# A change to a kernel

A Trainium2 kernel in raw Bass. Each change is traced through the code before it is run; then its result is given, and at the end why.

## The inputs

From the reference program:

~~~python
kernel_name = 'mk_gnn_ffn_d2_gnn_r16_6e0166'
~~~

The reference program's inputs, by name, type and shape:

~~~text
x: float32 [6250, 256]
src: int32 [100000]
dst: int32 [100000]
edge_attr_64: float32 [100000, 64]
edge_weight: float32 [100000]
L0_gnn_w_self: float32 [256, 256]
L0_gnn_w_neigh: float32 [256, 256]
L0_ffn_sW1: float32 [256, 256]
L0_ffn_sb1: float32 [256]
L0_ffn_sW2: float32 [256, 128]
L0_ffn_sb2: float32 [128]
L0_ffn_sW3: float32 [128, 256]
L0_ffn_sb3: float32 [256]
L0_ffn_eW1: float32 [4, 256, 128]
L0_ffn_eb1: float32 [4, 128]
L0_ffn_eW2: float32 [4, 128, 64]
L0_ffn_eb2: float32 [4, 64]
L0_ffn_eW3: float32 [4, 64, 256]
L0_ffn_eb3: float32 [4, 256]
L0_ffn_gW: float32 [256, 4]
L0_ffn_gb: float32 [4]
L1_gnn_u: float32 [64, 128]
L1_gnn_W1: float32 [448, 512]
L1_gnn_b1: float32 [512]
L1_gnn_W2: float32 [512, 256]
L1_gnn_b2: float32 [256]
L1_ffn_Wg: float32 [8, 256]
L1_ffn_bg: float32 [8]
L1_ffn_W1: float32 [8, 1024, 256]
L1_ffn_b1: float32 [8, 1024]
L1_ffn_W2: float32 [8, 256, 1024]
L1_ffn_b2: float32 [8, 256]
~~~

## The kernel

This version passes the check below. Parts that the changes do not touch are left out, as marked.

~~~python
import concourse.bass as bass
from concourse import mybir
from contextlib import ExitStack
import itertools
import math
P = 128
D = 256
N = 6250
NT = -(-N // P)
NP = NT * P
G = 7
NG = NT // G
E = 100000
RUN = 4
NC = -(-E // (P * RUN)) * RUN
EP = NC * P
PAD_KEY = NP
NB = NT + 1
RUNS = NC // RUN
# ... lines 20 to 32 stand in the diff
IJ = -(-NI4 // P)
AHEAD = 4
COUNT_ITS = 7
FIRST = 96
RANKS = 4
# ... lines 38 to 44 stand in the diff
ITS4 = NL // STEP4
ITS4_FROM = tuple(sum(ITEMS4[:n]) // STEP4 for n in range(len(SEGMENTS)))
assert ITS4 * STEP4 + HALF4 == NL and max(ITEMS4) <= IJ * P
assert COUNT_ITS * SLOTS + 1 == NT + 1
# ... lines 49 to 53 left out
RING = 8
assert NC + P <= 2 * 512
NX = 8
HX = 1024
W = 2 * P
NWIDE = -(-(2 * NP - NX * (W - 1)) // W)
EARLY = 4
NFIRST = -(-(2 * EARLY * G * P - NX * (W - 1)) // W) // 2 * 2
NBLK = (2 * NP - NWIDE * W + NX * (P - 1)) // P
NTAB = NWIDE + 2 + NBLK + 2
SPARE = NBLK + 2 - (2 * NP - NWIDE * W) // P
assert NFIRST >= 4 and NWIDE % 2 == 0 and NBLK % 2 == 1 and SPARE * P >= 2 * W and W == D
CAP = NP + P
ED = D + 1 + NX
# ... lines 68 to 71 left out
i32 = mybir.dt.int32
# ... lines 73 to 79 left out
        self.whole, self.at, self.end = whole, at, end
# ... lines 81 to 91 left out
    def __init__(self, engine, sem, base=0):
        self.engine, self.sem, self.base, self.n = engine, sem, base, 0
    def add(self, instruction):
        self.n += 1
        instruction.then_inc(self.sem, 1)
    def sync(self):
        self.engine.wait_ge(self.sem, self.base + self.n)
# ... lines 99 to 115 left out
def build(nc, a, out):
    ctx = ExitStack()
    def sb(name, shape, dt=f32, scope=None):
        if scope is not None:
            return scope.take(shape, dt)
        return ctx.enter_context(nc.sbuf_tensor(name, shape, dt))
    def sem(name):
        return ctx.enter_context(nc.semaphore(name))
    def dram(name, shape, dt=f32):
        return nc.dram_tensor(name, shape, dt, kind="Internal").ap()
    with ctx:
        xn_d = dram("xn_rows", [NP, D])
        edges_d = dram("sorted_edges", [EP, ER])
        item_d = dram("item_rows", [2, NL], i32)
        xd_d = dram("dispatched", [NX * CAP + SPARE * P, ED])
        degrees_d = dram("degrees_moved", [NB, P])
        hx_d = dram("hidden_parts", [NG * P, 4 * G * P])
        psum = ctx.enter_context(nc.psum_tensor("psum", [P, 8, 512], f32))
        ident = sb("ident", [P, P])
        iota_r = sb("iota_r", [P, P])
        upper = sb("upper", [P, P])
        ones = sb("ones", [P, P])
        xr = sb("xr", [P, NT, D])
        rstd = sb("rstd", [P, NT])
        nmr = sb("nmr", [P, NT])
        sd = sb("sd", [P, G])
        eps = sb("eps", [P, 1])
        acc = sb("acc", [P, NB, D], f32)
# ... lines 144 to 146 left out
        pos_i = sb("pos_i", [P, NC], i32, early)
        front = sb("front", [P, 5 * NC], f32, early)
        stage = front[:, 0:2 * SC * ER].rearrange("p (h c f) -> p h c f", h=2, c=SC)
        assert 2 * SC * ER <= 5 * NC
# ... lines 151 to 161 stand in the diff
        s_xn = [sem(f"xn_ready{h}") for h in range(len(XN_PARTS))]
        s_xst = [sem(f"xn_stored{h}") for h in range(2)]
        s_cum = sem("counts_ready")
# ... lines 165 to 172 stand in the diff
        s_row = sem("rows_ready")
        s_rst = sem("item_tables_moved")
        s_xdz = sem("dispatch_zeroed")
        s_turn = sem("turns")
        def alone(engine):
            engine.sem_inc(s_turn, 1)
        def banks(first, width):
            return psum[:, first:first + -(-width // 512), :].rearrange("p b n -> p (b n)")[:, 0:width]
        def top_two(own, gt, g1, rev, n, k0=0, k1=G):
# ... lines 182 to 196 left out
        def two_weights(own, g1, k0=0, k1=G):
# ... lines 198 to 204 left out
        ph = Room(arena, early.at, ARENA)
        if True:
            it_src = sb("it_src", [P, NC], i32, ph)
# ... lines 208 to 217 stand in the diff
            row4_i = sb("row4_i", [1, 2, NL], i32, ph)
            iota_i = sb("iota_i", [P, P], i32, ph)
            dst_i = front[:, 0 * NC:1 * NC].bitcast(i32)
            src_i = front[:, 1 * NC:2 * NC].bitcast(i32)
            dst_f = sb("dst_f", [P, NC], f32, ph)
            src_f = front[:, 2 * NC:3 * NC]
            junk = front[:, 3 * NC:4 * NC]
            junk2 = front[:, 4 * NC:5 * NC]
            thr = sb("thr", [P, NB], f32, ph)
            thr_h = sb("thr_h", [P, NB], f32, ph)
# ... lines 228 to 230 left out
            cum = sb("cum", [P, 1 + len(SEGMENTS), NB + 1], f32, ph)
# ... lines 232 to 234 left out
            up_i = sb("up_i", [P, NB + 1], i32, ph)
            c0_i = sb("c0_i", [P, NB + 1], i32, ph)
            c1_i = sb("c1_i", [P, NB + 1], i32, ph)
            ni = sb("ni", [P, NB], f32, ph)
# ... lines 239 to 246 left out
            sev_i = sb("sev_i", [P, IJ], i32, ph)
            sev_q = sb("sev_q", [P, IJ], i32, ph)
            base = sb("base", [P, len(SEGMENTS), NRANK], f32, ph)
            bnum = sb("bnum", [P, NRANK], f32, ph)
# ... lines 251 to 260 stand in the diff
            def bank(u):
                return u if u < RING - 2 else u - AHEAD
            def evicted(u):
                return u + 1 + AHEAD if bank(u) in (RING - 2 - AHEAD, RING - 1 - AHEAD) else u + 1
# ... lines 265 to 267 left out
            s_gat = [sem(f"l0_gathered{u}") for u in range(SLOTS)]
            s_got = sem("l0_runs_weighted")
            s_idx = sem("l0_indices_ready")
            s_rank = sem("ranked")
            s_cnt2 = sem("upper_counts")
# ... lines 273 to 292 stand in the diff
                    sp.wait_ge(s_row, 2)
                    sp.dma_start(item_d.unsqueeze(0), row4_i[:, :, :]).then_inc(s_rst, 16)
                    sp.wait_ge(s_rst, 16)
                @block.gpsimd
                def _(pool):
# ... lines 298 to 304 left out
                    own.add(pool.iota(zero[:, D:D + 1].bitcast(i32), pattern=[[0, 1]], base=NP, channel_multiplier=1))
                    own.add(pool.iota(bnum_i[:, :], pattern=[[1, NRANK]], base=0, channel_multiplier=0))
                    own.sync()
                    own.add(pool.affine_select(out=ident[:, :], in_=ident[:, :], compare_op=ALU.not_equal,
# ... lines 309 to 323 stand in the diff
                        for u in range(SLOTS):
                            if u in (0, IDX_PARTS[1]):
                                pool.wait_ge(s_idx, it * 2 + (u > 0) + 1)
                                alone(pool)
                            if u >= 2 or not first:
                                pool.wait_ge(s_gat[(u - 2) % SLOTS], it * (16 * RUN) + (16 * RUN if u >= 2 else 0))
# ... lines 330 to 344 left out
                    for c in range(BEGUN):
# ... lines 346 to 348 left out
                        pool.indirect_dma_start(
                            out=edges_d, out_offset=bass.IndirectOffsetOnAxis(ap=pos_i[:, c:c + 1], axis=0),
# ... lines 351 to 388 stand in the diff
                        for n, (c0, c1) in enumerate(SEGMENTS):
# ... lines 390 to 398 stand in the diff
                        for c in range(RUN):
                            row = rows[:, u * RUN + c, :]
                            last = nc.scalar.activation(row, row, ACT.Copy, scale=w_c[:, ds((it * SLOTS + u) * RUN + c, 1)])
# ... lines 402 to 415 left out
                    act.wait_ge(s_xdz, 32)
                @block.vector
                def _(dve):
                    own = Chain(dve, s_own)
# ... lines 420 to 426 stand in the diff
                    own.add(nc.vector.tensor_copy(bnum[:, :], bnum_i[:, :]))
                    own.add(nc.vector.memset(cum[:, :, 0:1], 0.0))
                    own.add(nc.vector.memset(base[:, :, :], 0.0))
# ... lines 430 to 455 stand in the diff
                        own.sync()
                        for k in range(G):
# ... lines 458 to 486 stand in the diff
                        own.add(nc.vector.tensor_scalar(c1_i[:, :], up_i[:, :], shift, None, ALU.arith_shift_right))
                        own.sync()
                        own.add(nc.vector.tensor_tensor(ni[:, :], c1_i[:, 1:NB + 1], c0_i[:, 0:NB], ALU.subtract))
# ... lines 490 to 495 stand in the diff
                        own.add(nc.vector.tensor_tensor(geq[:, :, :], iend[:, 0:NT].unsqueeze(1).to_broadcast([P, IJ, NT]),
                                                        item_f[:, :].unsqueeze(2).to_broadcast([P, IJ, NT]), ALU.is_le))
                        own.sync()
                        own.add(nc.vector.tensor_tensor(dif[:, :], dif[:, :], c0_i[:, 0:NB], ALU.add))
                        own.add(nc.vector.tensor_reduce(tab[:, 0, :], geq[:, :, :], AX.X, ALU.add))
                        own.sync()
                        own.add(nc.vector.tensor_tensor(ddif[:, :], dif[:, 1:NB], dif[:, 0:NT], ALU.subtract))
                        own.sync()
                        own.add(nc.vector.tensor_tensor(prod[:, :, :], geq[:, :, :],
                                                        ddif[:, :].unsqueeze(1).to_broadcast([P, IJ, NT]), ALU.mult))
                        own.sync()
                        own.add(nc.vector.tensor_reduce(tab[:, 1, :], prod[:, :, :], AX.X, ALU.add))
                        own.sync()
                        own.add(nc.vector.tensor_tensor(tab[:, 1, :], tab[:, 1, :], item_f[:, :], ALU.add))
# ... lines 510 to 524 stand in the diff
                    own.sync()
                    own.add(nc.vector.tensor_scalar(sev_q[:, :], sev_i[:, :], 16, None, ALU.arith_shift_right))
# ... lines 527 to 537 left out
                    dve.sem_inc(s_tab, 1)
                    dve.wait_ge(s_tabT, 1)
                    own.add(nc.vector.tensor_scalar(tile_b0[:, 0:NI4], psum[:, 7, 0:NI4], float(P), None, ALU.mult))
                    for n in range(2):
                        own.add(nc.vector.tensor_copy(row_i[:, 2 * n:2 * n + 2, 0:NI4], psum[0:1, n, :].rearrange("p (k i) -> p k i", k=2)))
# ... lines 543 to 548 stand in the diff
                    own.sync()
                    def table(row, at):
# ... lines 551 to 553 left out
                    def onehots(i, u, run):
                        dve.wait_ge(s_mm, i + 1)
                        nc.vector.scalar_tensor_tensor(
                            hot[:, u, :, :], iota_p.unsqueeze(1).to_broadcast([P, RUN, P]), tile_b0[:, ds(i, 1)],
                            dst_c[:, ds((run - 1) * RUN, RUN)].unsqueeze(2).to_broadcast([P, RUN, P]), ALU.add, ALU.is_equal).then_inc(s_hot, 1)
                    def products(first, half):
                        tiles = table(0, first + half * AHEAD)
                        runs = table(1, first + half * AHEAD + AHEAD)
                        for k in range(AHEAD):
                            u = half * AHEAD + k
                            onehots(first + u + AHEAD, (u + AHEAD) % RING, runs[k])
                            dve.wait_ge(s_mm, first + u + RING + 1)
                            dve.wait_ge(s_acc, first + u + RING)
                            there = acc[:, ds(tiles[k], 1), :].squeeze(1)
                            nc.vector.tensor_tensor(there, there, psum[:, bank(u), 0:D], ALU.add).then_inc(s_acc, 1)
# ... lines 569 to 574 stand in the diff
                    dve.wait_ge(s_acc, RING + FIRST)
                    dve.wait_ge(s_cnt2, NB + 1)
                    for n, (c0, c1) in enumerate(SEGMENTS):
# ... lines 578 to 582 left out
                    dve.sem_inc(s_cum, 1)
                    dve.wait_ge(s_off, 2)
                    for n, (c0, c1) in enumerate(SEGMENTS):
                        own.add(nc.vector.tensor_copy(starts[:, :], psum[:, 0, n * P:n * P + NB + 1]))
                        own.sync()
# ... lines 588 to 594 stand in the diff
                        own.add(nc.vector.tensor_copy(row4_i[:, :, i0:i1], psum[0:1, 2 + n, :].rearrange("p (k i) -> p k i", k=2)[:, :, 0:i1 - i0]))
                        own.sync()
                    dve.sem_inc(s_row, 1)
                    dve.sem_inc(s_rank, 1)
                    with dve.Fori(FIRST // RING, UNTIL // RING) as it:
                        def ranks(r):
# ... lines 601 to 610 left out
                            nc.vector.copy_predicated(pos[:, :], mask.bitcast(i32), rank[:, :]).then_inc(s_rank, 1)
# ... lines 612 to 619 left out
                    with dve.Fori(UNTIL // RING, NI_A // RING) as it:
                        for half in range(2):
                            products(it * RING, half)
# ... lines 623 to 643 stand in the diff
                                at = (n * IJ + j) * P
                                last = nc.tensor.matmul(psum[0:1, bank, at:at + P], tab[:, k, j:j + 1], ident[:, :], start=True, stop=True)
# ... lines 646 to 652 left out
                    def products(it):
                        for half in range(2):
# ... lines 655 to 658 left out
                            for k in range(AHEAD):
                                u = half * AHEAD + k
                                pe.wait_ge(s_hot, it * RING + u + 1)
                                pe.wait_ge(s_acc, it * RING + evicted(u))
# ... lines 663 to 670 left out
                    pe.wait_ge(s_cum, 2)
# ... lines 672 to 674 left out
                    last.then_inc(s_off, 1)
# ... lines 676 to 694 left out
        if True:
# ... lines 696 to 721 left out
            g1 = {n: sb("g1_" + n, [P, G], f32, ph3) for n in ("m", "s", "r", "v1", "k1", "v2", "k2", "d", "x", "t", "w1", "w2")}
# ... lines 723 to 731 left out
            def columns(c):
                return slice(CHAINS[c][0] * P, (CHAINS[c][-1] + 1) * P)
# ... lines 734 to 824 left out
            with nc.Block() as block:
                @block.sync
                def _(sp):
# ... lines 828 to 845 left out
                    ):
                        with nc.allow_non_contiguous_dma(reason="a few hundred biases"):
                            sp.dma_start(dst, src).then_inc(s_w3, 16)
# ... lines 849 to 857 left out
                    with nc.allow_non_contiguous_dma(reason="a few hundred biases"):
# ... lines 859 to 867 left out
                        ):
                            sp.dma_start(dst, src).then_inc(s_w3, 16)
                    sp.dma_start(hx5[:, :, :].rearrange("p m n -> p (m n)"), hx_d[0:P, :]).then_inc(s_hx, 16)
                    sp.wait_ge(s_add, RING + NL)
                    sp.dma_start(degrees_d.unsqueeze(0), aggT[EA:EA + 1, :, :]).then_inc(s_deg_in, 16)
# ... lines 873 to 876 left out
                def _(pool):
# ... lines 878 to 899 left out
                    for turn in range(TURNS):
                        pool.wait_ge(s_sca[turn], 16 * EACH * PER_TURN * (NC // SC // 2))
# ... lines 902 to 904 left out
                    for g in range(NG):
                        x = xr[:, g * G:(g + 1) * G, :]
                        pool.tensor_tensor(x, x, gb2[:, :].unsqueeze(1).to_broadcast([P, G, D]), ALU.add).then_inc(s_c5, 1)
                @block.scalar
                def _(act):
                    act.wait_ge(s_w3, 16 * 18)
                    act.wait_ge(s_c3, 7)
                    def xn_rows(c, g):
# ... lines 913 to 915 left out
                        for k in CHAINS[c]:
                            t = g * G + k
                            nc.scalar.activation(xs[:, k, :], xr[:, t, :], ACT.Identity,
                                                 bias=nmr[:, t:t + 1], scale=rstd[:, t:t + 1]).then_inc(s_xs, 1)
# ... lines 920 to 927 left out
                    def deviation3(c, g):
                        act.wait_ge(s_v3, nth(c, g) + 1)
                        nc.scalar.activation(ln["sd"][:, span(c)], ln["mv"][:, span(c), 1], ACT.Sqrt, bias=eps[:, :]).then_inc(s_sd3, 1)
                    def ffn_rows(c, g):
# ... lines 932 to 934 left out
                        for k in CHAINS[c]:
                            last = nc.scalar.activation(yr[:, k, :], xr[:, g * G + k, :], ACT.Identity,
                                                        bias=ln["nmr"][:, k:k + 1], scale=ln["rstd"][:, k:k + 1])
                        last.then_inc(s_y, 1)
                    def ffn(c, g):
# ... lines 940 to 944 left out
                        for m in range(6):
                            if m == 5:
                                act.wait_ge(s_df, nth(c, g) + 1)
                                nc.scalar.activation(g1["x"][:, span(c)], g1["d"][:, span(c)], ACT.Exp).then_inc(s_ex2, 1)
                            act.wait_ge(s_h1, nth(c, g) * 6 + m + 1)
                            nc.scalar.activation(h1[:, m, columns(c)], psum[:, 4 * c + m % 3, 0:w], ACT.Relu, bias=b1[:, m:m + 1]).then_inc(s_h1c, 1)
                        for m in range(3):
                            act.wait_ge(s_h2, nth(c, g) * 3 + m + 1)
                            nc.scalar.activation(h2[:, m, columns(c)], psum[:, 4 * c + m, 0:w], ACT.Relu, bias=b2[:, m:m + 1]).then_inc(s_h2c, 1)
# ... lines 954 to 956 left out
                    def first_rows(c, g):
                        act.wait_ge(s_ln6, nth(c, g) + 1)
                        act.wait_ge(s_t2, 2 * nth(c, g) + 2)
                        for k in CHAINS[c]:
                            last = nc.scalar.activation(yr[:, k, :], xr[:, g * G + k, :], ACT.Identity,
                                                        bias=ln["nmr"][:, k:k + 1], scale=ln["rstd"][:, k:k + 1])
# ... lines 963 to 1033 left out
                def _(pe):
                    pe.wait_ge(s_w3, 16 * 18)
                    pe.wait_ge(s_c3, 7)
                    def gnn(c, g, ahead=False):
                        n = len(CHAINS[c])
                        def transposes(i):
# ... lines 1040 to 1043 left out
                            for j in range(4):
                                rows = xs[:, k, j * P:(j + 1) * P] if j < 2 else acc[:, g * G + k, (j - 2) * P:(j - 1) * P]
# ... lines 1046 to 1203 left out
                        nc.vector.scalar_tensor_tensor(ln["nmr"][:, span(c)], ln["mv"][:, span(c), 0], -1.0, ln["rstd"][:, span(c)],
                                                       ALU.mult, ALU.mult).then_inc(signal, 1)
# ... lines 1206 to 1327 left out
                    def add(it, u, tile):
                        dve.wait_ge(s_prd, STEP4 + it * STEP4 + u + 1)
                        dve.wait_ge(s_add, RING + it * STEP4 + u)
                        there = aggT[:, ds(tile, 1), :].squeeze(1)
                        nc.vector.tensor_tensor(there, there, psum[0:EA + 1, bank4(u), 0:P], ALU.add).then_inc(s_add, 1)
# ... lines 1333 to 1361 left out
        if True:
# ... lines 1363 to 1410 left out
            NARROW = NWIDE + 2
            LAST = NX * CAP + (SPARE - 1) * P
# ... lines 1413 to 1427 left out
            with nc.Block() as block:
# ... lines 1429 to 1577 left out
                def _(act):
# ... lines 1579 to 1587 left out
                    def hidden(g):
                        for q in range(8):
                            m, (c0, c1) = q % 4, HALVES[q // 4]
                            act.wait_ge(s_hadd, g * 8 + q + 1)
                            nc.scalar.activation(h5[:, m, c0:c1], h5[:, m, c0:c1], ACT.Relu,
                                                 bias=hbias[:, m:m + 1]).then_inc(s_hc5, 1)
                    def gate_rows(g):
# ... lines 1595 to 1597 left out
                        for k in range(G):
                            nc.scalar.activation(xs6[:, g % 3, k, 0:D], xr[:, ds(g * G + k, 1), :].squeeze(1), ACT.Identity,
                                                 bias=ln6["nmr"][:, k:k + 1], scale=ln6["rstd"][:, k:k + 1]).then_inc(s_y6, 1)
# ... lines 1601 to 1632 left out
                    def wide_relu(j, e, m):
                        act.wait_ge(s_const, 1)
                        act.wait_ge(s_m1, j * M + m + 2)
                        for i in range(2):
                            nc.scalar.activation(wide_hT[:, m + i, :], psum[:, 1 + m // 2, i * W:(i + 1) * W], ACT.Relu,
                                                 bias=fb1[:, ds(e, 1), m + i]).then_inc(s_hta, 1)
                    def wide_weigh(j, u, e):
                        act.wait_ge(s_meta, j + 1)
                        for h in range(2):
                            act.wait_ge(s_const, 1)
                            act.wait_ge(s_yb, j * 2 + h + 2)
                            nc.scalar.activation(wide_y[:, u, h, :], wide_y[:, u, h, :], ACT.Copy,
                                                 scale=wide_meta[:, u, h, ds(e + 1, 1)]).then_inc(s_yw, 1)
# ... lines 1646 to 1661 left out
                    def narrow(j, u):
                        e = act.value_load(etab[0:1, ds(j + NARROW, 1)], min_val=0, max_val=NX - 1)
                        for m in (0, 4):
                            act.wait_ge(s_const, 1)
                            act.wait_ge(s_m1, j * M + m + 2 + M * NWIDE)
                            for i in range(2):
                                nc.scalar.activation(hT[:, m + i, :], psum[:, 1 + m // 2, i * P:(i + 1) * P], ACT.Relu,
                                                     bias=fb1[:, ds(e, 1), m + i]).then_inc(s_hta, 1)
# ... lines 1670 to 1678 left out
                def _(pe):
# ... lines 1680 to 1814 left out
                    def rows(j, u, e):
# ... lines 1816 to 1834 left out
                def _(dve):
# ... lines 1836 to 1842 left out
                    def node_columns(g):
                        for n, (c0, c1) in enumerate(HALVES):
                            dve.wait_ge(s_t5, PHASES * 2 + g * 2 + n + 1)
                            mean = aggT[0:EA, ds(g * G + c0 // P, (c1 - c0) // P), :]
                            nc.vector.tensor_tensor(mean, mean, psum[0:EA, n, 0:c1 - c0].rearrange("p (k n) -> p k n", n=P), ALU.mult).then_inc(s_tc5, 1)
                    def add_parts(g):
                        dve.wait_ge(s_hx, g * 16 + 16)
                        for q in range(8):
                            m, (c0, c1) = q % 4, HALVES[q // 4]
                            dve.wait_ge(s_h5, PHASES * 4 + g * 8 + q + 1)
                            nc.vector.tensor_tensor(h5[:, m, c0:c1], psum[:, 4 + q % 4, 0:c1 - c0], hx5[:, m, c0:c1], ALU.add).then_inc(s_hadd, 1)
# ... lines 1854 to 1867 left out
                    def deviations(g):
# ... lines 1869 to 1875 left out
                        nc.vector.scalar_tensor_tensor(ln6["nmr"][:, :], ln6["mv"][:, :, 0], -1.0, ln6["rstd"][:, :],
                                                       ALU.mult, ALU.mult).then_inc(s_ln6, 1)
                    def gates(g):
                        dve.wait_ge(s_lg6, g + 1)
                        nc.vector.tensor_tensor(gt5["g"][:, :, :], psum[:, 7 if g == NG - 1 else 2, 0:NX * G].rearrange("p (k e) -> p k e", e=NX),
                                                fbg[:, :].unsqueeze(1).to_broadcast([P, G, NX]), ALU.add).then_inc(s_gl6, 1)
                        dve.wait_ge(s_gl6, g + 2)
                        top_two(own, gt5, g5, rev5, NX)
                        nc.vector.tensor_tensor(g5["d"][:, :], g5["v2"][:, :], g5["v1"][:, :], ALU.subtract).then_inc(s_df6, 1)
# ... lines 1885 to 1939 left out
                    def places_of(a0, a1):
# ... lines 1941 to 1944 left out
                        dve.sem_inc(s_tab, 1)
# ... lines 1946 to 1960 left out
                    def fillers():
                        nc.vector.memset(zero8[:, 0:D], 0.0).then_inc(s_n7, 1)
                        nc.vector.memset(zero8[:, D + 1:ED], 0.0).then_inc(s_n7, 1)
# ... lines 1964 to 1970 left out
                    def other_tables():
                        b0, c0 = NFIRST, NWIDE + 2
# ... lines 1973 to 2065 left out
                    def columns(j, u):
                        dve.wait_ge(s_xt, j + 1 + TURNED)
                        if not isinstance(j, int):
                            dve.wait_ge(s_meta, j - 1 + TURNED)
                        nc.vector.tensor_copy(early[:, u, :], xb[:, u, D:ED])
                        nc.vector.tensor_copy(xbT[:, u, :, :].rearrange("p c n -> p (c n)"), psum[:, 0, 0:2 * P]).then_inc(s_xc, 1)
                    columns(0, 0)
                    def narrow(j, u, more=True):
# ... lines 2074 to 2083 left out
                        nc.vector.tensor_tensor(yb[:, u, :], psum[:, 5 + u, 0:D], fb2[:, ds(e, 1), :].squeeze(1), ALU.add).then_inc(s_yb, 1)
# ... lines 2085 to 2088 left out
def kernel(**inputs):
    import numpy as _np
    import concourse.bacc as _bacc
    from concourse import mybir as _mybir
# ... lines 2093 to 2102 stand in the diff
        "w_neigh": given["L0_gnn_w_neigh"].transpose(1, 0),
        "f_Wg": given["L1_ffn_Wg"].transpose(1, 0),
        "f_W1": given["L1_ffn_W1"].transpose(0, 2, 1),
# ... lines 2106 to 2123 left out
~~~

## The check

Each version is built for the chip and then run in the instruction-level simulator with its race detector on. The run must end, and the outputs must be finite and agree with the reference within bounds. A version can fail by a data race, a semaphore race, a deadlock, NaN or inf, wrong values, a read of memory that it has not written, or a refusal by the build. The simulator fills memory that was never written with NaN and refuses most reads of bytes that still belong to an earlier tile. The race detector takes semaphore waits and drains, with what follows from them, as order. Queue order serves between TensorE's matmuls and transposes, except in the row-tile case below; on another engine it does not order a compute instruction's write after an earlier compute instruction's read, whatever the distance. It also counts as data races, when nothing orders them, two engines on one PSUM bank and 32-partition quadrant, reads included; two matmuls from different row tiles of one tiling mode into one bank and quadrant; and two Pool instructions in which different Q7 cores both read or both write the same 16 partitions, the cores being counted from each operand's start partition. A wait on an engine's compute instruction covers its earlier compute instructions. Most reads of SBUF or PSUM bytes last written under another tensor's name are refused, padding included.

## Change 1, to the kernel above

~~~diff
--- before.py
+++ after.py
@@ -20,13 +20,11 @@
 SLOTS = 7
 ITS = RUNS // SLOTS
 assert ITS * SLOTS == RUNS
-QC = 112
-QJ = NC // QC
-COL_PARTS = ((0, 4), (4, QJ))
+EQ = 98
+EJ = RUNS // EQ
+XN_BUFFERS = SLOTS * RUN // G
 IDX_PARTS = (0, 3, SLOTS)
-HALF_B = 25
-X_PARTS = ((0, 1), (1, 3), (3, NG))
-assert QC * QJ == NC
+assert EQ * EJ == RUNS and XN_BUFFERS == 4
 STEP4 = 16
 HALF4 = 4
 NI4 = -(-(-(-E // (P * RUN)) + NT - 1) // STEP4) * STEP4
@@ -38,7 +36,7 @@
 UNTIL = 200
 NI_A = 248
 assert NI_A % 8 == 0 and FIRST % 8 == 0 and UNTIL % 8 == 0
-assert RUNS + NT - 1 <= NI_A <= NI4
+assert RUNS + NB - 1 <= NI_A <= NI4
 SEGMENTS = ((0, 448), (448, 672), (672, NC))
 ITEMS4 = tuple((c1 - c0) // RUN + NT - 1 for c0, c1 in SEGMENTS)
 NL = sum(ITEMS4)
@@ -151,11 +149,11 @@
         s_att = [sem(f"attributes_loaded{h}") for h in range(2)]
         s_sca = [sem(f"scattered{turn}") for turn in range(TURNS)]
         s_const = sem("constants")
-        s_x = [sem(f"x_loaded{g}") for g in range(len(X_PARTS))]
+        s_x = [sem(f"x_loaded{g}") for g in range(NG)]
         s_dst = sem("dst_loaded")
         s_src = sem("src_loaded")
         s_own = sem("vector_own")
-        s_sgn = sem("source_counts")
+        s_end = sem("run_ends_loaded")
         s_var = sem("variance_ready")
         s_sd = sem("deviation_ready")
         s_ln = sem("rstd_ready")
@@ -165,8 +163,6 @@
         s_off = sem("offsets_in_psum")
         s_cols = sem("source_rows_loaded")
         s_cols2 = sem("edge_rows_loaded")
-        s_ef = sem("edge_rows_as_floats")
-        s_et = sem("edge_rows_transposed")
         s_ec = sem("edge_columns_ready")
         s_tab = sem("tables_ready")
         s_tabT = sem("tables_in_rows")
@@ -208,10 +204,10 @@
             dst_c = sb("dst_c", [P, NC], f32, ph)
             w_c = sb("w_c", [P, NC], f32, ph)
             rows = sb("rows", [P, SLOTS * RUN, D], f32, ph)
-            shared = sb("shared", [P, 5 * QJ * P], f32, ph)
-            hot = shared[:, 0:RING * RUN * P].rearrange("p (u c n) -> p u c n", u=RING, c=RUN)
-            raw_f = shared[0:QC, 0:3 * QJ * P].rearrange("p (n j e) -> p n j e", n=3, j=QJ)
-            raw_i = shared[0:QC, 3 * QJ * P:5 * QJ * P].bitcast(i32).rearrange("p (n j e) -> p n j e", n=2, j=QJ)
+            hot = sb("hot", [P, RING, RUN, P], f32, ph)
+            ends_i = sb("ends_i", [EQ, 2 * EJ], i32, ph)
+            ends_f = sb("ends_f", [EQ, 2 * EJ], f32, ph)
+            below = sb("below", [EQ, 2 * EJ, NB], f32, ph)
             idx = sb("idx", [P, SLOTS * RUN], i32, ph)
             tile_b0 = sb("tile_b0", [P, NI4 + AHEAD], f32, ph)
             row_i = sb("row_i", [1, 4, NI4 + AHEAD], i32, ph)
@@ -251,10 +247,13 @@
             bnum_i = sb("bnum_i", [P, NRANK], i32, ph)
             stats = sb("stats", [P, G, 6], f32, ph)
             mv = sb("mv", [P, G, 2], f32, ph)
-            xn_st = sb("xn_st", [P, G, D], f32, ph)
+            def xn_st(g, k0, k1):
+                return rows[:, g % XN_BUFFERS * G + k0:g % XN_BUFFERS * G + k1, :]
+            src_c = dst_f[:, :].bitcast(i32)
+            src_t = junk[:, :].bitcast(i32)
+            src_p = junk2[:, :]
             zero = sb("zero", [P, ED], f32, ph)
             kb = sb("kb", [P, NC], f32, ph)
-            halves = [j[:, :].bitcast(bf16).rearrange("p (h c) -> p h c", h=2) for j in (junk, junk2)]
             kept = psum[:, RING - 2:RING, :].rearrange("p b n -> p (b n)")
             mask, iota_p = kept[:, 0:NC], kept[:, NC:NC + P]
             rank, pos = dst_f, sb("pos", [P, NC], f32, ph)
@@ -273,20 +272,23 @@
             with nc.Block() as block:
                 @block.sync
                 def _(sp):
-                    sp.dma_start(dst_i[:, :], a["dst"].rearrange("(p c) -> p c", p=P)).then_inc(s_dst, 16)
-                    sp.dma_start(raw_i[:, 0, :, :], a["src"].rearrange("(j q e) -> q j e", q=QC, e=P)).then_inc(s_cols, 16)
-                    for n, (g0, g1) in enumerate(X_PARTS):
-                        sp.dma_start(xr[:, g0 * G:g1 * G, :],
-                                     a["x"][g0 * G * P:g1 * G * P, :].rearrange("(t p) d -> p t d", p=P)).then_inc(s_x[n], 16)
-                    sp.dma_start(raw_i[:, 1, :, :], a["dst"].rearrange("(j q e) -> q j e", q=QC, e=P)).then_inc(s_cols2, 16)
-                    sp.dma_start(raw_f[:, 2, :, :], a["w"].rearrange("(j q e) -> q j e", q=QC, e=P)).then_inc(s_cols2, 16)
+                    sp.dma_start(ends_i[:, :], a["dst_ends"]).then_inc(s_end, 16)
+                    def load_x(g):
+                        sp.dma_start(xr[:, g * G:(g + 1) * G, :], a["x"][:, g * G:(g + 1) * G, :]).then_inc(s_x[g], 16)
+                    load_x(0)
+                    load_x(1)
+                    sp.dma_start(src_c, a["src_c"]).then_inc(s_cols, 16)
+                    for g in range(2, NG):
+                        load_x(g)
+                    sp.dma_start(dst_i[:, :], a["dst_c"]).then_inc(s_dst, 16)
+                    sp.dma_start(w_c[:, :], a["w_c"]).then_inc(s_cols2, 16)
                     sp.dma_start(src_i[:, :], a["src"].rearrange("(p c) -> p c", p=P)).then_inc(s_src, 16)
+                    stored = xn_d.rearrange("(p t) d -> p t d", p=P)
                     for g in range(NG):
                         for h, tiles in enumerate(XN_PARTS):
                             sp.wait_ge(s_xn[h], (g + 1) * len(tiles))
-                            first = (g * G + tiles[0]) * P
-                            sp.dma_start(xn_d[first:first + len(tiles) * P, :].rearrange("(t p) d -> p t d", p=P),
-                                         xn_st[:, tiles[0]:tiles[-1] + 1, :]).then_inc(s_xst[h], 16)
+                            sp.dma_start(stored[:, g * G + tiles[0]:g * G + tiles[-1] + 1, :],
+                                         xn_st(g, tiles[0], tiles[-1] + 1)).then_inc(s_xst[h], 16)
                     sp.wait_ge(s_rank, 1)
                     for h in range(2):
                         sp.dma_start(stage[:, h, :, :], a["attr"].rearrange("(p c) f -> p c f", p=P)[:, h * SC:(h + 1) * SC, :]).then_inc(s_att[h], 16)
@@ -309,15 +311,15 @@
                                                fill=1.0, base=0, pattern=[[-1, P]], channel_multiplier=1))
                     own.add(pool.affine_select(out=upper[:, :], in_=ones[:, :], compare_op=ALU.is_gt,
                                                fill=0.0, base=0, pattern=[[1, P]], channel_multiplier=-1))
-                    own.add(pool.memset(acc[:, :, :], 0.0))
                     for g in range(NG):
                         pool.wait_ge(s_ln, g + 1)
-                        if g > 0:
-                            pool.wait_ge(s_xst[1], 16 * g)
+                        if g >= XN_BUFFERS:
+                            pool.wait_ge(s_xst[1], 16 * (g - XN_BUFFERS + 1))
                         for k in XN_PARTS[1]:
                             t = g * G + k
-                            pool.tensor_scalar(xn_st[:, k, :], xr[:, t, :], rstd[:, t:t + 1], nmr[:, t:t + 1],
+                            pool.tensor_scalar(xn_st(g, k, k + 1).squeeze(1), xr[:, t, :], rstd[:, t:t + 1], nmr[:, t:t + 1],
                                                ALU.mult, ALU.add).then_inc(s_xn[1], 1)
+                        own.add(pool.memset(acc[:, g * G:NB if g == NG - 1 else (g + 1) * G, :], 0.0))
                     for h in range(2):
                         pool.wait_ge(s_xst[h], 16 * NG)
                     def gathers(it, first):
@@ -351,38 +353,33 @@
                             in_=stage[:, 0, c, :], in_offset=None).then_inc(s_sca[batch % TURNS], 16)
                 @block.scalar
                 def _(act):
-                    act.wait_ge(s_own, 2)
-                    act.wait_ge(s_const, 7)
-                    act.dma_start(xd_d[NX * CAP:NX * CAP + SPARE * P, :].rearrange("(r p) d -> p r d", p=P),
-                                  zero[:, :].unsqueeze(1).to_broadcast([P, SPARE, ED])).then_inc(s_xdz, 16)
-                    act.dma_start(out["y"][NP:NP + P, :], zero[:, 0:D]).then_inc(s_xdz, 16)
                     def deviation(g):
                         act.wait_ge(s_var, g + 1)
                         nc.scalar.activation(sd[:, :], mv[:, :, 1], ACT.Sqrt, bias=eps[:, :]).then_inc(s_sd, 1)
                     def normalised(g):
                         act.wait_ge(s_ln, g + 1)
-                        if g > 0:
-                            act.wait_ge(s_xst[0], 16 * g)
+                        if g >= XN_BUFFERS:
+                            act.wait_ge(s_xst[0], 16 * (g - XN_BUFFERS + 1))
                         for k in XN_PARTS[0]:
                             t = g * G + k
-                            nc.scalar.activation(xn_st[:, k, :], xr[:, t, :], ACT.Identity,
+                            nc.scalar.activation(xn_st(g, k, k + 1).squeeze(1), xr[:, t, :], ACT.Identity,
                                                  bias=nmr[:, t:t + 1], scale=rstd[:, t:t + 1]).then_inc(s_xn[0], 1)
                     deviation(0)
                     for g in range(NG - 1):
                         deviation(g + 1)
                         normalised(g)
                     normalised(NG - 1)
-                    act.wait_ge(s_ec, 2)
+                    act.wait_ge(s_ec, 1)
                     def indices(part, first):
                         c0, c1 = IDX_PARTS[part] * RUN, IDX_PARTS[part + 1] * RUN
                         nc.scalar.activation(idx[:, c0:c1], it_src[:, ds(first + c0, c1 - c0)], ACT.Copy).then_inc(s_idx, 1)
                     for part in range(2):
                         indices(part, 0)
-                    act.wait_ge(s_sgn, 1)
-                    for b in range(HALF_B, NB):
-                        act.wait_ge(s_sgn, max(b - HALF_B, 1))
-                        nc.scalar.activation(halves[1][:, b % 2, :], dst_f[:, :], ACT.Sign, scale=-1.0, bias=thr_h[:, b:b + 1],
-                                             accum_out=cum[:, 0, b + 1:b + 2]).then_inc(s_sgn, 1)
+                    act.wait_ge(s_own, 2)
+                    act.wait_ge(s_const, 7)
+                    act.dma_start(xd_d[NX * CAP:NX * CAP + SPARE * P, :].rearrange("(r p) d -> p r d", p=P),
+                                  zero[:, :].unsqueeze(1).to_broadcast([P, SPARE, ED])).then_inc(s_xdz, 16)
+                    act.dma_start(out["y"][NP:NP + P, :], zero[:, 0:D]).then_inc(s_xdz, 16)
                     def source_count(b):
                         act.wait_ge(s_const, 1)
                         act.wait_ge(s_cnt2, b + 1)
@@ -390,9 +387,8 @@
                             last = nc.scalar.activation(junk2[:, c0:c1], src_f[:, c0:c1], ACT.Sign, scale=-1.0, bias=thr_h[:, ds(b, 1)],
                                                         accum_out=cum[:, 1 + n, ds(b + 1, 1)])
                         last.then_inc(s_cnt2, 1)
-                    act.wait_ge(s_sgn, NB - HALF_B + 1)
                     source_count(0)
-                    act.wait_ge(s_ec, 6)
+                    act.wait_ge(s_cols2, 16)
                     def weigh(it, u):
                         act.wait_ge(s_const, 1)
                         act.wait_ge(s_gat[u], it * (16 * RUN) + 16 * RUN)
@@ -420,7 +416,7 @@
                     dve.sem_inc(s_acc, RING)
                     own.add(nc.vector.memset(zero[:, 0:D], 0.0))
                     own.add(nc.vector.memset(zero[:, D + 1:ED], 0.0))
-                    dve.wait_ge(s_const, 11)
+                    dve.wait_ge(s_const, 8)
                     own.add(nc.vector.tensor_copy(iota_r[:, :], iota_i[:, :]))
                     own.add(nc.vector.tensor_copy(thr[:, :], thr_i[:, 1:NB + 1]))
                     own.add(nc.vector.tensor_copy(item_f[:, :], item_i[:, :]))
@@ -430,26 +426,16 @@
                     own.add(nc.vector.memset(pos[:, :], 0.0))
                     own.add(nc.vector.memset(row_i[:, :, NI4:NI4 + AHEAD], 1))
                     own.add(nc.vector.memset(tile_b0[:, NI4:NI4 + AHEAD], 0.0))
+                    own.add(nc.vector.memset(c0_i[:, 0:1], 0))
+                    own.add(nc.vector.memset(c1_i[:, 0:1], 0))
                     own.add(nc.vector.tensor_scalar(thr_h[:, :], thr_i[:, 1:NB + 1], -0.5, None, ALU.add))
-                    dve.wait_ge(s_dst, 16)
-                    own.add(nc.vector.tensor_copy(dst_f[:, :], dst_i[:, :]))
-                    dve.wait_ge(s_cols, 16)
-                    nc.vector.tensor_copy(raw_f[:, 0, :, :], raw_i[:, 0, :, :]).then_inc(s_ef, 1)
+                    dve.wait_ge(s_end, 16)
+                    own.add(nc.vector.tensor_copy(ends_f[:, :], ends_i[:, :]))
                     own.sync()
-                    dve.sem_inc(s_sgn, 1)
-                    def columns(n, to):
-                        for h, (j0, j1) in enumerate(COL_PARTS):
-                            dve.wait_ge(s_et, 2 * n + h + 1)
-                            here = psum[:, 2 * n + h, 0:(j1 - j0) * QC]
-                            if n == 0:
-                                last = nc.vector.tensor_scalar(to[:, j0 * QC:j1 * QC], here, float(NP - 1), None, ALU.min)
-                            else:
-                                last = nc.vector.tensor_copy(to[:, j0 * QC:j1 * QC], here)
-                            last.then_inc(s_ec, 1)
+                    nc.vector.tensor_tensor(below[:, :, :], ends_f[:, :].unsqueeze(2).to_broadcast([EQ, 2 * EJ, NB]),
+                                            thr[0:EQ, :].unsqueeze(1).to_broadcast([EQ, 2 * EJ, NB]), ALU.is_lt).then_inc(s_cum, 1)
                     for g in range(NG):
-                        for n, (g0, g1) in enumerate(X_PARTS):
-                            if g == g0:
-                                dve.wait_ge(s_x[n], 16)
+                        dve.wait_ge(s_x[g], 16)
                         own.sync()
                         for k in range(G):
                             own.add(nc.vector.bn_stats(stats[:, k, :], xr[:, g * G + k, :]))
@@ -458,29 +444,29 @@
                             own.add(nc.vector.bn_aggr(mv[:, k, :], stats[:, k, :]))
                         own.sync()
                         dve.sem_inc(s_var, 1)
-                        if g == 0:
-                            columns(0, it_src)
+                        if g == 3:
+                            dve.wait_ge(s_cols, 16)
+                            own.add(nc.vector.tensor_scalar(src_t, src_c, 7, None, ALU.arith_shift_right))
+                            own.sync()
+                            own.add(nc.vector.scalar_tensor_tensor(src_p, src_t, -float(P), src_c, ALU.mult, ALU.add))
+                            own.sync()
+                            nc.vector.scalar_tensor_tensor(it_src[:, :], src_p, float(NT), src_t, ALU.mult, ALU.add).then_inc(s_ec, 1)
                         dve.wait_ge(s_sd, g + 1)
                         own.add(nc.vector.reciprocal(rstd[:, g * G:(g + 1) * G], sd[:, :]))
                         own.sync()
                         nc.vector.scalar_tensor_tensor(nmr[:, g * G:(g + 1) * G], mv[:, :, 0], -1.0, rstd[:, g * G:(g + 1) * G],
                                                        ALU.mult, ALU.mult).then_inc(s_ln, 1)
                         dve.wait_ge(s_ln, g + 1)
-                    dve.wait_ge(s_cols2, 32)
-                    nc.vector.tensor_copy(raw_f[:, 1, :, :], raw_i[:, 1, :, :]).then_inc(s_ef, 1)
-                    dve.wait_ge(s_src, 16)
-                    nc.vector.tensor_copy(src_f[:, :], src_i[:, :]).then_inc(s_cnt2, 1)
-                    for b in range(HALF_B):
-                        if b >= 2:
-                            dve.wait_ge(s_own, own.n - 1)
-                        own.add(nc.vector.tensor_scalar(halves[0][:, b % 2, :], dst_f[:, :], thr[:, b:b + 1], None,
-                                                        ALU.is_lt, ALU.add, accum_out=cum[:, 0, b + 1:b + 2]))
-                    columns(1, dst_c)
-                    columns(2, w_c)
-                    def item_tables(runs_per_item, first, end):
-                        shift = runs_per_item.bit_length() - 1
+                    dve.wait_ge(s_off, 1)
+                    own.add(nc.vector.tensor_copy(c0_i[:, 1:NB + 1], psum[:, 6, NB:2 * NB]))
+                    own.add(nc.vector.tensor_copy(c1_i[:, 1:NB + 1], psum[:, 6, 0:NB]))
+                    own.sync()
+                    own.add(nc.vector.tensor_tensor(ni[:, :], c1_i[:, 1:NB + 1], c0_i[:, 0:NB], ALU.subtract))
+                    own.sync()
+                    def runs_of_tiles(edges_per_run):
+                        shift = edges_per_run.bit_length() - 1
                         own.add(nc.vector.tensor_copy(st_i[:, :], starts[:, :]))
-                        own.add(nc.vector.tensor_scalar(up_i[:, :], starts[:, :], float(runs_per_item - 1), None, ALU.add))
+                        own.add(nc.vector.tensor_scalar(up_i[:, :], starts[:, :], float(edges_per_run - 1), None, ALU.add))
                         own.add(nc.vector.tensor_tensor(nz[:, :], starts[:, 1:NB + 1], starts[:, 0:NB], ALU.is_gt))
                         own.sync()
                         own.add(nc.vector.tensor_scalar(c0_i[:, :], st_i[:, :], shift, None, ALU.arith_shift_right))
@@ -490,6 +476,7 @@
                         own.sync()
                         own.add(nc.vector.tensor_tensor(ni[:, :], ni[:, :], nz[:, :], ALU.mult))
                         own.sync()
+                    def item_tables(first, end):
                         own.add(nc.vector.tensor_tensor_scan(iend[:, :], ni[:, :], ni[:, :], 0.0, ALU.add, ALU.bypass))
                         own.sync()
                         own.add(nc.vector.tensor_tensor(dif[:, :], ni[:, :], iend[:, :], ALU.subtract))
@@ -510,15 +497,7 @@
                         own.sync()
                         own.add(nc.vector.tensor_scalar(tab[:, 1, :], tab[:, 1, :], float(first), float(end - 1), ALU.add, ALU.min))
                         own.sync()
-                    dve.wait_ge(s_sgn, NB - HALF_B + 1)
-                    upper_half = cum[:, 0, HALF_B + 1:NB + 1]
-                    own.add(nc.vector.tensor_scalar(upper_half, upper_half, float(NC), 0.5, ALU.add, ALU.mult))
-                    own.sync()
-                    dve.sem_inc(s_cum, 1)
-                    dve.wait_ge(s_off, 1)
-                    own.add(nc.vector.tensor_copy(starts[:, :], psum[:, 6, 0:NB + 1]))
-                    own.sync()
-                    item_tables(P * RUN, 0, RUNS)
+                    item_tables(0, RUNS)
                     own.add(nc.vector.tensor_scalar(sev_i[:, :], tab[:, 1, :], 9363.0, None, ALU.mult))
                     own.add(nc.vector.tensor_tensor(upto[:, :, :], item_f[:, :].unsqueeze(2).to_broadcast([P, IJ, NB]),
                                                     c0_i[:, 0:NB].unsqueeze(1).to_broadcast([P, IJ, NB]), ALU.subtract))
@@ -543,6 +522,11 @@
                     own.sync()
                     dve.sem_inc(s_row, 1)
                     own.add(nc.vector.tensor_copy(iota_p, iota_r[:, :]))
+                    dve.wait_ge(s_dst, 16)
+                    own.add(nc.vector.tensor_copy(dst_c[:, :], dst_i[:, :]))
+                    dve.wait_ge(s_src, 16)
+                    nc.vector.tensor_copy(src_f[:, :], src_i[:, :]).then_inc(s_cnt2, 1)
+                    own.sync()
                     own.add(nc.vector.tensor_scalar(dst_i[:, :], src_i[:, :], 7, None, ALU.arith_shift_right))
                     own.sync()
                     own.add(nc.vector.tensor_copy(kb[:, :], dst_i[:, :]))
@@ -569,6 +553,7 @@
                     runs = table(1, 0)
                     for u in range(AHEAD):
                         onehots(u, u, runs[u])
+                    dve.wait_ge(s_const, 10 + NG)
                     with dve.Fori(0, FIRST // RING) as it:
                         for half in range(2):
                             products(it * RING, half)
@@ -588,7 +573,8 @@
                         own.add(nc.vector.tensor_tensor(base[:, n, 0:NB], psum[:, 1, n * P:n * P + NB], starts[:, 0:NB], ALU.add))
                         own.sync()
                         own.add(nc.vector.tensor_scalar(base[:, n, 0:NB], base[:, n, 0:NB], float(c0 * P - 1), None, ALU.add))
-                        item_tables(P * RUN, c0 // RUN, c1 // RUN)
+                        runs_of_tiles(P * RUN)
+                        item_tables(c0 // RUN, c1 // RUN)
                         dve.sem_inc(s_tab, 1)
                         dve.wait_ge(s_tabT, 2 + n)
                         i0, i1 = sum(ITEMS4[:n]), sum(ITEMS4[:n + 1])
@@ -623,21 +609,12 @@
                 @block.tensor
                 def _(pe):
                     pe.sem_inc(s_mm, RING)
-                    pe.wait_ge(s_const, 11)
-                    def columns(n):
-                        for h, (j0, j1) in enumerate(COL_PARTS):
-                            for j in range(j0, j1):
-                                last = nc.tensor.transpose(psum[:, 2 * n + h, (j - j0) * QC:(j - j0 + 1) * QC], raw_f[:, n, j, :], ident[0:QC, 0:QC])
-                            last.then_inc(s_et, 1)
-                    pe.wait_ge(s_ef, 1)
-                    columns(0)
-                    pe.wait_ge(s_cols2, 32)
-                    pe.wait_ge(s_ef, 2)
-                    columns(1)
-                    columns(2)
+                    pe.wait_ge(s_const, 10)
                     pe.wait_ge(s_cum, 1)
-                    nc.tensor.matmul(psum[:, 6, 0:NB + 1], ones[:, :], cum[:, 0, :], start=True, stop=True).then_inc(s_off, 1)
-                    pe.wait_ge(s_ec, 6)
+                    for j in range(EJ):
+                        last = nc.tensor.matmul(psum[:, 6, 0:2 * NB], ones[0:EQ, :], below[:, :, :].rearrange("p (k j) b -> p j k b", j=EJ)[:, j, :, :],
+                                                start=j == 0, stop=j == EJ - 1)
+                    last.then_inc(s_off, 1)
                     def in_rows(bank, kinds):
                         for n, k in enumerate(kinds):
                             for j in range(IJ):
@@ -2093,10 +2070,13 @@
     from concourse.bass_utils import run_bass_kernel_spmd as _run
     given = {name: _np.asarray(v) for name, v in inputs.items()}
     arrays = {
-        "x": _np.pad(given["x"], ((0, NP - N), (0, 0))),
+        "x": _np.pad(given["x"], ((0, NP - N), (0, 0))).reshape(NT, P, D).transpose(1, 0, 2),
         "src": _np.pad(given["src"], (0, EP - E), constant_values=PAD_KEY),
-        "dst": _np.pad(given["dst"], (0, EP - E), constant_values=PAD_KEY),
-        "w": _np.pad(given["edge_weight"], (0, EP - E)),
+        "src_c": _np.pad(given["src"], (0, EP - E), constant_values=PAD_KEY).reshape(NC, P).transpose(1, 0),
+        "dst_c": _np.pad(given["dst"], (0, EP - E), constant_values=PAD_KEY).reshape(NC, P).transpose(1, 0),
+        "dst_ends": _np.pad(given["dst"], (0, EP - E), constant_values=PAD_KEY).reshape(EJ, EQ, P * RUN)[:, :, ::P * RUN - 1]
+                    .transpose(1, 2, 0).reshape(EQ, 2 * EJ),
+        "w_c": _np.pad(given["edge_weight"], (0, EP - E)).reshape(NC, P).transpose(1, 0),
         "attr": _np.concatenate([_np.pad(given["edge_attr_64"], ((0, EP - E), (0, 0))), _np.ones((EP, 1), _np.float32),
                                  _np.pad(given["src"], (0, EP - E), constant_values=PAD_KEY).astype(_np.int32).view(_np.float32)[:, None]], axis=1),
         "w_self": given["L0_gnn_w_self"].transpose(1, 0),
~~~

### Trace

1. The hunks in order.
 - Constants: EQ=98, EJ=2, XN_BUFFERS=4. NC=784, RUNS=196, NT=49, NB=50, NG=7, G=7. The item bound becomes RUNS+NB-1.
 - Semaphores: s_x becomes one per group, s_end is added, and s_sgn, s_ef and s_et go.
 - Buffers: `shared` is split into `hot`, `ends_i`, `ends_f` and `below`. `xn_st` becomes a function giving four windows of `rows`. src_c, src_t and src_p alias dst_f, junk and junk2.
 - SP: new loads, and stores of xn in "(p t) d" order, on s_xst[h].
 - Pool: the acc memset is split into NG parts. The xn wait becomes `16 * (g - XN_BUFFERS + 1)`.
 - ACT: the zero DMAs move later, `normalised` gets the same new wait, and the Sign counts over `dst_f` go.
 - DVE: `below`, index arithmetic, c0_i/c1_i from PSUM bank 6, item_tables split, dst_c copied from dst_i.
 - PE: the transposes go, and two accumulating matmuls go into bank 6.
 - Host: new array layouts.

2. Run counts. `dst_ends` is [EJ, EQ, 512] with step 511, so it keeps elements 0 and 511 of each run. After transpose(1,2,0) the columns are (k j), k=0 for first keys. PE sums over 98 partitions and j=0,1, giving columns 0:50 (first keys below thr) and 50:100 (last keys below thr). With sorted dst the first count is ceil(start/512) and the second floor(start/512). `c1_i` takes 0:NB and `c0_i` takes NB:2*NB, which matches. Column 0 of both is zeroed by a memset.

3. Dropping `nz` in the first table: does an empty tile do harm? It gets c1-c0 = 0 or 1 item, whose one-hot matches nothing, so it adds zero. The total is at most 196+49=245, within 248. The segment tables still call `runs_of_tiles`, which keeps nz. Closed.

4. Matmul operands. `ones[0:EQ, :]` and `below` both start at partition 0 with K=98. The output is 100 fp32 in one bank. start at j=0 and no other group in bank 6 leave the accumulation sound. The moving operand keeps two free dims, [2, 50], against a flat 100-column output; the counts agree. `pe.wait_ge(s_cum, 1)` follows the increment on the tensor_tensor, and DVE reads after s_off 1.

5. Gather indices. Node t*128+p is stored at row p*49+t, and x is loaded as [P, NT, D]. The code computes src>>7, then src-128*t, then p*49+t. Maximum is 127*49+48=6271. The pad key 6272 gives t=49, p=0, row 49, a written row with weight 0. The arithmetic stays far below 2^24. DVE syncs between the links. ACT reads `it_src` after s_ec 1, which covers them. Closed.

6. Aliases. src_c lives in dst_f, whose last integer read is synced well before `rank` reuses it. src_p in junk2 is read by the instruction incrementing s_ec. ACT waits `s_ec, 1` before writing junk2 in source_count. `dst_c` is copied from dst_i, then `own.sync()` precedes the shift that overwrites dst_i. Closed.

7. s_const counts. The old total 11 ended at the acc memset. Hence upper is 10, ident 9, bnum_i 8 and zero's iota 7. DVE waits 8, after which it reads iota and bnum_i. PE waits 10. DVE waits 10+NG=17 before the first `products`, exactly the last of seven acc memsets. ACT no longer waits s_const before the first Sqrt, but s_var 1 comes from DVE after its wait for 8, so setup of eps up to there is covered. Closed.

8. Space: `shared` took 4480 words, while hot, ends and below take 4096+8+200=4304 words. `xn_st` of 7168 bytes is gone. The footprint shrinks.

9. Deadlock: ACT waits s_ec 1, produced at DVE's g==3. ACT has by then only to supply deviations, and DVE needs s_sd 4 after the s_ec instruction, which ACT issues before `act.wait_ge(s_ec, 1)`. s_cols comes from an unconditional load. Source_count(0) waits s_cnt2, which does not depend on it. No cycle is visible.

10. The ring of xn stores. Group g uses window g%4, so g=4 writes the rows that g=0's store reads. SP issues each store with `.then_inc(s_xst[h], 16)` after only `sp.wait_ge(s_xn[h], (g + 1) * len(tiles))`. SP never waits for a store. ACT for g=0..3 has no wait on s_xst[0], so stores 0, 1, 2 and 3 of half 0 can all be in flight on the one semaphore.

11. Does `act.wait_ge(s_xst[0], 16)` at g=4 mean store 0 has finished? The Trainium skill's DMA page states that each participating engine adds to the semaphore as its share lands, that completion is not FIFO per issuing engine, and that two DMAs in flight sharing one semaphore let a wait for 16·(k+1) pass early. Concretely, 10 increments from store 0 plus 6 from store 1 reach 16 while store 0 still reads window 0. The same holds for g=5 (32) and g=6 (48), and for Pool on s_xst[1].

12. Did the earlier form have this? It waited `16 * g` before producing g with one buffer. Store g therefore could not be issued before stores 0..g-1 of that half had all arrived. Only one was in flight and the total was exact. The new form lets four overlap.

13. Could another edge close it? The production of g=4 waits on s_ln 5, which descends from x loads, DVE statistics and ACT's Sqrt; none descends from a store. SP's order of issue does not order the increments that two of its stores in flight make on one semaphore. The final `pool.wait_ge(s_xst[h], 16 * NG)` is a full total, so the gathers into `rows` are safe, but it comes after the reuse. The suspicion stands.

14. Other shared semaphores: s_x, s_end, s_cols, s_dst, s_src and s_cols2 each have one load, waited at 16. These are clean.

15. Weighing. Tables, indices, aliases and counts trace correctly. The one fault is the intermediate threshold on s_xst with several stores outstanding: different increments can meet the wait. It is an ordering fault present in the program structure, first met at g=4 on ACT or Pool. The bytes at risk are the store's source window, but the root is the ambiguous semaphore wait. The forecast is a semaphore race, with a data race on the window of `rows` as the other name for it.

Verdict before the run: it fails with a semaphore race (chance of passing: 25 in 100).

### Result

The version failed with a semaphore race.

~~~text
SemaphoreRace: Pool (I-135) waits for semaphore $122 xn_stored1 >= 16, which can be met by SP (I-67) (incremented it to 16) and also by SP (I-75) (incremented it to 48): on hardware the wait may pass after either.
~~~

## Trying a fix

Steps 10 and 11 found this: Pool's wait on `xn_stored1` for 16, reachable by SP's I-67 (to 16) and I-75 (to 48), is group 4's. `s_xst[0]` has the same slip. Each window needs its own semaphore; both halves share it, adding only two semaphores.

~~~diff
--- before.py
+++ after.py
@@ -159,5 +159,5 @@
         s_ln = sem("rstd_ready")
         s_xn = [sem(f"xn_ready{h}") for h in range(len(XN_PARTS))]
-        s_xst = [sem(f"xn_stored{h}") for h in range(2)]
+        s_xst = [sem(f"xn_stored{b}") for b in range(XN_BUFFERS)]
         s_cum = sem("counts_ready")
         s_off = sem("offsets_in_psum")
@@ -289,5 +289,5 @@
                             sp.wait_ge(s_xn[h], (g + 1) * len(tiles))
                             sp.dma_start(stored[:, g * G + tiles[0]:g * G + tiles[-1] + 1, :],
-                                         xn_st(g, tiles[0], tiles[-1] + 1)).then_inc(s_xst[h], 16)
+                                         xn_st(g, tiles[0], tiles[-1] + 1)).then_inc(s_xst[g % XN_BUFFERS], 16)
                     sp.wait_ge(s_rank, 1)
                     for h in range(2):
@@ -315,5 +315,5 @@
                         pool.wait_ge(s_ln, g + 1)
                         if g >= XN_BUFFERS:
-                            pool.wait_ge(s_xst[1], 16 * (g - XN_BUFFERS + 1))
+                            pool.wait_ge(s_xst[g % XN_BUFFERS], 32 * (g // XN_BUFFERS))
                         for k in XN_PARTS[1]:
                             t = g * G + k
@@ -321,6 +321,6 @@
                                                ALU.mult, ALU.add).then_inc(s_xn[1], 1)
                         own.add(pool.memset(acc[:, g * G:NB if g == NG - 1 else (g + 1) * G, :], 0.0))
-                    for h in range(2):
-                        pool.wait_ge(s_xst[h], 16 * NG)
+                    for b in range(XN_BUFFERS):
+                        pool.wait_ge(s_xst[b], 32 * len(range(b, NG, XN_BUFFERS)))
                     def gathers(it, first):
                         for u in range(SLOTS):
@@ -360,5 +360,5 @@
                         act.wait_ge(s_ln, g + 1)
                         if g >= XN_BUFFERS:
-                            act.wait_ge(s_xst[0], 16 * (g - XN_BUFFERS + 1))
+                            act.wait_ge(s_xst[g % XN_BUFFERS], 32 * (g // XN_BUFFERS))
                         for k in XN_PARTS[0]:
                             t = g * G + k
~~~

A window's semaphore reaches 32 only when both halves of its first group have landed. One half's next store may add while the other engine still waits, but that store follows a wait for the same 32, so the increments stay ordered. The final totals are 64, 64, 64 and 32. No cycle arises, since groups 0 to 3 wait for no store. The risks are the semaphore total, a left-out use of `s_xst`, and a fault hidden so far. Chance of passing: 77 in 100.

The patched version passed the check.

The run confirms that `s_xst` counted per window ends the race and that no other fault stops this version; the patched version was not run on a chip. The patch cures the fault and keeps all four windows. It gives up a little overlap: from g = 4, ACT and Pool each wait for both halves' stores of a window, where each writes only its own half. That no left-out line uses `s_xst` was a guess, and the pass supports it.

## Why change 1 failed

The deciding rule comes from the message and the Trainium skill's DMA page: completion is not FIFO per issuing engine, and DMAs in flight on one semaphore can fill each other's count. Before the change, the wait for `16 * g` ahead of group g let only one store per half be outstanding. A chip could be harmed: group 4 could overwrite a window still being stored, corrupting `xn_d` (not run).

The trace in hindsight. Steps 10 to 13 decided it, and they hold: four unwaited stores, the partial total 16, and no other edge from a store.

Recounted: the thresholds 16, 32 and 48 for g = 4, 5 and 6; 196 + 49 = 245 items; 4480 words against 4096 + 8 + 200 = 4304; and `10 + NG` = 17. In the patched version the waits for g = 4, 5 and 6 are all 32, on three different semaphores, and the final totals are 64, 64, 64 and 32.

Step 7 rests partly on left-out lines: the setup of `eps` and which semaphore Pool's chain uses are not printed. The split of 10 and 6 increments in step 11 is an illustration.

The failing run settles only the shared semaphore. The patched version changes only the lines of `s_xst`, so its pass bears also on the tables, the aliases and the `s_const` counts as the change left them.

To carry over. When a change adds buffers to a DMA store ring, check for each wait that every increment it does not count is ordered after the wait, or after the increments that it counts. A threshold that was exact with one store in flight can become ambiguous with several. One semaphore per buffer restores it where a buffer's next store is issued only after a wait for the full count of its earlier ones; here the other half's next store may raise the count to 48 while an engine still waits for 32, and that is safe.
